# A change to a kernel

A Trainium2 kernel in raw Bass. Each change is traced through the code before it is run; then its result is given, and at the end why.

## The inputs

The reference program's inputs, by name, type and shape:

~~~text
L0_attn_x: float32 [8, 256, 128]
L0_attn_w_kv_down: float32 [128, 128]
L0_attn_w_kv_up: float32 [128, 2048]
L0_attn_w_q: float32 [128, 1024]
L0_attn_w_out: float32 [1024, 128]
L0_ffn_Wqkv: float32 [6, 128, 3072]
L0_ffn_q_scale: float32 [6, 64]
L0_ffn_k_scale: float32 [6, 64]
L0_ffn_Wo: float32 [6, 1024, 128]
L0_ffn_ln_g: float32 [6, 128]
L0_ffn_ln_b: float32 [6, 128]
L0_ffn_W1: float32 [6, 128, 682]
L0_ffn_b1: float32 [6, 682]
L0_ffn_W2: float32 [6, 341, 128]
L0_ffn_b2: float32 [6, 128]
~~~

## The kernel

This version passes the check below. Parts that the changes do not touch are left out, as marked.

~~~python
import itertools
from contextlib import ExitStack
import numpy as np
import concourse.bass as bass
from concourse import mybir
F32 = mybir.dt.float32
BF16 = mybir.dt.bfloat16
F32R = mybir.dt.float32r
ALU = mybir.AluOpType
ACT = mybir.ActivationFunctionType
AX_X = mybir.AxisListType.X
ds = bass.ds
P = 128
NB, T = 8, 256
# ... lines 15 to 17 left out
G, HG = 4, 4
HD = H * D
GW = HG * D
# ... lines 21 to 26 left out
N_SMALL = 4 * HG + 6 + 3
# ... lines 28 to 30 left out
ROOT = 2.0 ** 15
# ... lines 32 to 37 left out
GROUPS = UNITS * G
# ... lines 39 to 53 left out
def constants():
# ... lines 55 to 78 left out
    rot = np.concatenate([cos * scale * (QK_SCALE * ROOT), sin * scale * (QK_SCALE * ROOT), cos / scale * ROOT, sin / scale * ROOT], 1)
    put("rot", np.tile(rot, (HG, 1)))
    return c
def build(nc, x, w_kv_down, w_kv_up, w_q, w_out, Wqkv, q_scale, k_scale, Wo, ln_g, ln_b, W1, b1, W2, b2, const, out):
    with ExitStack() as ctx:
        def sb(name, shape, dt=F32):
            return ctx.enter_context(nc.sbuf_tensor(name, shape, dt))
        def sem(name):
            return ctx.enter_context(nc.semaphore(name))
        consts = sb("consts", [P, NCONST])
        def con(name):
            at, n = CONST[name]
            return consts[:, at:at + n]
        ident = con("ident")
        ident_b = sb("ident_b", [P, P], BF16)
        mask_b = {"causal": sb("mask_causal_b", [P, P], BF16), "local": sb("mask_local_b", [P, 4 * KEYS], BF16)}
        stats = sb("stats", [P, 4, NB * TT])
        xs = sb("xs", [P, NB, T + 1])
        attn = sb("attn", [P, NB, T])
        xh = sb("xh", [P, NB, T])
        x_high = sb("x_high", [P, 2, T], F32R)
        x_low = sb("x_low", [P, 2, T], F32R)
        wdown = sb("wdown", [P, P])
        w_stage = sb("w_stage", [P, 3, GW])
        w_high = sb("w_high", [P, RING, 3, GW], F32R)
        w_low = sb("w_low", [P, RING, 3, GW], F32R)
        wo = sb("wo", [P, HD // P, P])
        w1 = sb("w1", [P, 2 * INNER])
        w2 = sb("w2", [P, 3, P])
        par_rows = sb("par_rows", [NPAR * DEPTH, P])
        pars = sb("pars", [P, NPAR, DEPTH])
        par_rot = sb("par_rot", [P, LG + 2])
        gain = sb("gain", [P, 2])
        gate_bias = sb("gate_bias", [P, 3])
        out_bias = sb("out_bias", [P, 4])
        tabs = sb("tabs", [P, 4, 2, T])
        rot_u = sb("rot_u", [P, 2, 2, T])
        rot_v = sb("rot_v", [P, 2, 2, T])
        sq = sb("sq", [P, 2, 2, T])
        sqs = sb("sqs", [P, 2, T])
        z = sb("z", [P, G, 2, 2, T])
        zqk = sb("zqk", [P, G, 2, 2, T])
        v_sb = sb("v_sb", [P, 2, TT, HD])
        v_late = sb("v_late", [P, 2, TT, HD])
        nm = sb("nm", [P, HG, TT])
        z_rows = z.rearrange("p g a b t -> p (g a b t)").rearrange("p (n c) -> p n c", c=P)
        x_rows, xn_rows = z_rows[:, 0:NB * TT, :], z_rows[:, NB * TT:2 * NB * TT, :]
        probs = sb("probs", [P, HG, 3 * P])
        probs_t = sb("probs_t", [P, HG, 3 * P])
        scored = probs.rearrange("p h c -> p (h c)")[:, 0:HG * 2 * KEYS].rearrange("p (a k r) -> p a k r", a=2, r=KEYS)
        spread = probs_t.rearrange("p h c -> p (h c)")[:, 0:HG * TILES * KEYS].rearrange("p (h s c) -> p h s c", h=HG, s=TILES)
        late_wide = probs.rearrange("p h c -> p (h c)")[:, 2 * T:6 * T].rearrange("p (q a t) -> p q a t", q=2, a=2)
        late_rows = probs_t.rearrange("p h c -> p (h c)")[:, 4 * T:6 * T].rearrange("p (q t) -> p q t", q=2)
        rsum = sb("rsum", [P, HG, TT])
        rrec = sb("rrec", [P, HG, TT])
        yt = sb("yt", [P, HD // P, T])
        xc = sb("xc", [P, T])
        xc2 = sb("xc2", [P, T])
        ln_v = sb("ln_v", [P, T])
        rstd = sb("rstd", [P, T])
        gate = sb("gate", [P, 3, 2 * T])
        hid = sb("hid", [P, 3, 2 * T])
        tiny = sb("tiny", [P, 2])
        hid_flat, gate_flat = (a.rearrange("p c t -> p (c t)") for a in (hid, gate))
        causal_stage = [w_stage] + [a.rearrange("p (j n) -> p j n", j=3) for a in (hid_flat[:, 0:3 * GW], hid_flat[:, 3 * GW:6 * GW], gate_flat[:, 0:3 * GW])]
# ... lines 144 to 152 stand in the diff
        bank = [pair_bank[:, 0, :], pair_bank[:, 1, :]] + [ctx.enter_context(nc.psum_tensor(f"bank{i}", [P, 512], F32)) for i in range(2, 8)]
        B_T, B_M, B_X = bank[2], bank[3], bank[6]
        both = pair_bank[:, :, 0:4 * KEYS].rearrange("p a (k r) -> p a k r", r=KEYS)
        B_S, B_Q, B_K, B_Y, B_N = bank[:4], bank[4], bank[5], bank[6], bank[7]
        names = """const_in const_late x_in0 x_in1 x_in2 x_in3 x_back small_in wkv_down_in cw_in0 cw_in1 cw_in2 cw_in3 wo_in out_dma
            tiny_ready zeros_ready masks_ready mean centred squared var_sum rstd_ln rstd_row xn_ready xnt_done xt_ready xs_ready
            pars_turned pars_ready c_split_high c_high c_split_done cq_high cq_split ck_high ck_split down_done latent_ready
            q_done k_done zq_ready zk_ready v_done v_ready qk_done nm_ready exp_done rrec_ready pn_ready pt_done pt_dve pt_act pv_done
# ... lines 161 to 167 stand in the diff
        S = {n: sem(n) for n in names}
        def after(eng, name, value):
            if not (isinstance(value, int) and value <= 0):
                eng.wait_ge(S[name], value)
        def late_pair(g, has):
            return "s2" in has if g else "post" in has
        def first_batch(step, ph, g):
            step(ph, -1, ("s1",), g, 1)
        def middle(eng, step, ph, behind=None):
            for g in range(G):
                step(ph, 0, ("s1", "s2"), g, 0)
                if behind:
                    behind(g)
            with eng.Fori(0, NB // 2 - 1) as r:
                for odd in (1, 0):
                    for g in range(G):
                        step(ph, 2 * r + 2 - odd, ("s1", "s2", "post"), g, odd)
        def last_batch(step, ph, slot):
            for g in range(G):
                step(ph, NB - 1, ("s2", "post"), g, 1)
                slot(g - G)
        def turn(step, ph, has):
            step(ph, NB, has, 0, 0)
        def stream(slot):
            for s in range(GROUPS):
                slot(s)
        def active(s, first, last):
            return first <= s < last
        def mlp_slot(s, first):
            return s % (2 * G) == first % (2 * G) and first <= s < first + 2 * G * MLPS
        def lays_mask(n):
            return n > 0 and n % (2 * G) != 1
        def masks_laid(n):
            return n - (n + 2 * G - 1) // (2 * G)
        def place(m):
            return (m // LAYER * G + G + m % G) % RING
        def layer_begun(s, at):
            l, k = divmod(s - at, LAYER)
            return l + 1 if k == 0 and 0 <= l < DEPTH - 1 else 0
        W, N, L = UNITS - 1, GROUPS - 1, MLPS - 1
        UP_BANKS, GATE_BANKS, ROW_BANKS = (0, 1, 4), (3, 2, 5), (5, 7, 7, 0)
        block = ctx.enter_context(nc.Block())
        @block.sync
        def _(sp):
            def rows_in(p):
                sp.dma_start(x_rows[:, 2 * TT * p:2 * TT * (p + 1), :], x[2 * p:2 * p + 2, :, :].rearrange("b (t p) c -> p (b t) c", p=P)).then_inc(S[f"x_in{p}"], 16)
            def causal_weights(g):
                cols = slice(g * GW, (g + 1) * GW)
                sp.dma_start(causal_stage[g][:, 0, :], w_q[:, cols]).then_inc(S[f"cw_in{g}"], 16)
                sp.dma_start(causal_stage[g][:, 1:3, :], w_kv_up.rearrange("p (k n) -> p k n", k=2)[:, :, cols]).then_inc(S[f"cw_in{g}"], 16)
            first = CONST["blk"][0]
            rows_in(0)
            sp.dma_start(consts[:, 0:first], const[:, 0:first]).then_inc(S["const_in"], 16)
            causal_weights(0)
            sp.dma_start(wdown[:, :], w_kv_down).then_inc(S["wkv_down_in"], 16)
            causal_weights(1)
            rows_in(1)
            causal_weights(2)
            causal_weights(3)
            rows_in(2)
            rows_in(3)
            sp.dma_start(consts[:, first:NCONST], const[:, first:NCONST]).then_inc(S["const_late"], 16)
            sp.dma_start(wo[:, :, :], w_out.rearrange("(c p) n -> p c n", p=P)).then_inc(S["wo_in"], 16)
            def gate_weights(l):
                sp.dma_start(w1[:, INNER:2 * INNER], W1[ds(l, 1), :, INNER:2 * INNER].rearrange("a p n -> (a p) n")).then_inc(S["w1_gate_in"], 16)
            def up_weights(l):
                sp.dma_start(w1[:, 0:INNER], W1[ds(l, 1), :, 0:INNER].rearrange("a p n -> (a p) n")).then_inc(S["w1_up_in"], 16)
            def down_weights(l):
                row = W2[ds(l, 1), :, :].rearrange("a p n -> (a p) n")
                sp.dma_start(w2[:, 0:2, :], row[0:2 * P, :].rearrange("(c p) n -> p c n", p=P)).then_inc(S["w2_in"], 16)
                sp.dma_start(w2[0:CW[2], 2, :], row[2 * P:INNER, :]).then_inc(S["w2_in"], 16)
            def qkv_weights(l, g):
                row = Wqkv[ds(l, 1), :, :].rearrange("a p (j n) -> (a p) j n", j=3)
                sp.wait_ge(S["split_done"], G * l + g) if l or g else sp.wait_ge(S["c_split_done"], G)
                sp.dma_start(w_stage[:, :, :], row[:, :, g * GW:(g + 1) * GW]).then_inc(S["w_in"], 16)
            def out_weights(l, g):
                row = Wo[ds(l, 1), :, :].rearrange("a (c p) n -> p (a c) n", p=P)
                sp.dma_start(wo[:, 2 * g:2 * g + 2, :], row[:, 2 * g:2 * g + 2, :]).then_inc(S[f"wo_in{g}"], 16)
            gate_weights(0)
            up_weights(0)
            down_weights(0)
            n_small = 0
            def small(dst, src):
                nonlocal n_small
                sp.dma_start(dst, src).then_inc(S["small_in"], 16)
                n_small += 1
            def param_rows(j):
                return par_rows[j * DEPTH:(j + 1) * DEPTH]
            sp.wait_ge(S["zeros_ready"], 2)
            for hh in range(HG):
                for half in range(2):
                    cols, own = slice(32 * hh, 32 * hh + 32), slice(32 * half, 32 * half + 32)
                    small(param_rows(Q1 + half)[:, cols], q_scale[:, own])
                    small(param_rows(K1 + half)[:, cols], k_scale[:, own])
            for c in range(3):
                for at, j in ((0, BA), (INNER, BG)):
                    small(param_rows(j + c)[:, 0:CW[c]], b1[:, at + c * P:at + c * P + CW[c]])
            for src, j in ((ln_g, LG), (ln_b, LB), (b2, B2)):
                small(param_rows(j), src)
            assert n_small == N_SMALL
            for g in range(G):
                qkv_weights(0, g)
            def slot(s):
                if active(s, -3, GROUPS - 3):
                    g, odd = (s + 3) % G, (s + 3) // G % 2
                    cols = slice(g * GW, (g + 1) * GW)
# ... lines 274 to 284 stand in the diff
                    if s + 2 < G:
                        sp.wait_ge(S["qk_done"], HG * (STEPS - G + s + 3))
                    for pair in range(2):
                        for half in range(2):
                            sp.dma_start(zqk[half:P:2, g, :, pair, :], z[64 * pair:64 * pair + 64, g, :, half, :]).then_inc(S[f"z_in{g}"], 16)
                if 0 <= s < G:
                    if s == 0:
                        sp.wait_ge(S["wo_done"], NB + 1)
                    out_weights(0, s)
                for g, at in enumerate((-26, -20, -15, -5)):
                    l = layer_begun(s, LAYER + at)
                    if l:
                        qkv_weights(l, g)
                for g in range(G):
                    l = layer_begun(s, LAYER - 1 + g)
                    if l:
                        sp.wait_ge(S["lwo_done"], s - 1)
                        out_weights(l, g)
                l = layer_begun(s, LAYER + 8)
                if l:
                    sp.wait_ge(S["gate_done"], 3 * PAIRS * l)
                    gate_weights(l)
                l = layer_begun(s, LAYER + 13)
                if l:
                    sp.wait_ge(S["up_done"], 3 * PAIRS * l)
                    up_weights(l)
                l = layer_begun(s, LAYER + 14)
                if l:
                    sp.wait_ge(S["mlp_done"], PAIRS * l)
                    down_weights(l)
            for s in range(FIRST, GROUPS):
                slot(s)
            sp.wait_ge(S["scores_done"], GROUPS)
            sp.dma_start(x_rows[:, :, :], x.rearrange("b (t p) c -> p (b t) c", p=P)).then_inc(S["x_back"], 16)
            for p in range(PAIRS):
                sp.wait_ge(S["rows_ready"], p + 1)
                b0 = 2 * p
                sp.dma_start(out[b0:b0 + 2, :, :].rearrange("b (t p) c -> p (b t) c", p=P),
                             xn_rows[:, TT * b0:TT * b0 + 2 * TT, :]).then_inc(S["out_dma"], 16)
            sp.wait_ge(S["out_dma"], 16 * PAIRS)
        @block.gpsimd
        def _(pool):
            pool.memset(tiny[:, 0:1], 2.0 ** -64).then_inc(S["tiny_ready"], 1)
            pool.wait_ge(S["tiny_ready"], 1)
            pool.memset(tiny[:, 1:2], EPS).then_inc(S["tiny_ready"], 1)
            pool.wait_ge(S["tiny_ready"], 2)
            pool.memset(xs[64:P, :, 0:1], 0.0).then_inc(S["zeros_ready"], 1)
            pool.wait_ge(S["zeros_ready"], 1)
            pool.memset(par_rows[:, :], 0.0).then_inc(S["zeros_ready"], 1)
            pool.memset(v_late[0:WIN, :, 0, :], 0.0).then_inc(S["spread_zero"], 1)
            def high_part(src, r, high):
                pool.tensor_copy(w_high[:, r, :, :], src[:, :, :]).then_inc(S[high], 1)
            def low_part(src, r, high, count, done):
                pool.wait_ge(S[high], count)
                pool.tensor_tensor(w_low[:, r, :, :], src[:, :, :], w_high[:, r, :, :].bitcast(F32), ALU.subtract).then_inc(S[done], 1)
            def normalise(m, idx):
                zs = z[:, m % G, idx, :, :]
                return pool.tensor_tensor(zs, wide(m)[:, idx, :].unsqueeze(1).broadcast_to([P, 2, T]), zs, ALU.mult)
            def rotated(m, idx, prod, mark):
                pool.wait_ge(S[prod], m + 1)
                after(pool, f"z_in{m % G}", 16 * HG * (m // G))
                pool.tensor_tensor(z[:, m % G, idx, :, :], rot_u[:, idx, :, :], rot_v[:, idx, ::-1, :], ALU.add).then_inc(S[mark], 1)
            def split_input(unit, b, odd):
                src = xs[:, b, 0:T]
                pool.tensor_copy(x_high[:, odd, :], src).then_inc(S["x_high_ready"], 1)
                pool.wait_ge(S["x_high_ready"], unit + 1)
                pool.tensor_tensor(x_low[:, odd, :], src, x_high[:, odd, :].bitcast(F32), ALU.subtract).then_inc(S["x_split"], 1)
            def slot(s):
                g = s % G
                one, near = active(s, -4, GROUPS - 4), active(s, -2, GROUPS - 2)
                if s == 0:
                    pool.wait_ge(S["pv_done"], STEPS)
                    pool.memset(spread[:, :, :, :], 0.0).then_inc(S["spread_zero"], 1)
# ... lines 358 to 364 stand in the diff
                    normalise(s + 2, 0).then_inc(S["zn_ready"], 1)
                if one:
                    pool.wait_ge(S["k_square"], s + 5)
                    pool.wait_ge(S["q_square"], s + 5)
                    after(pool, "n_done", s + 4)
                    pool.tensor_tensor(sqs[:, :, :], sq[:, :, 0, :], sq[:, :, 1, :], ALU.add).then_inc(S["sums_ready"], 1)
                    rotated(s + 4, 0, "q_prod", "q_summed")
                if g == 0 and active(s, -4, GROUPS - 8):
                    unit = (s + 8) // G
                    after(pool, "lv_done", G * (unit - 1))
                    after(pool, "mlp_res", (unit - NB) // 2 + 1)
                    if unit < NB:
                        pool.wait_ge(S["v_done"], STEPS)
                        pool.wait_ge(S["xs_ready"], 2 * NB)
                    else:
                        pool.wait_ge(S["lres_done"], unit - NB + 1)
                    split_input(unit, unit % NB, unit % 2)
                for g, (first, second) in enumerate(((-22, -21), (-17, -16), (-7, -6), (-4, -3))):
                    l = layer_begun(s, LAYER + first)
                    if l:
                        pool.wait_ge(S["w_in"], 16 * (G * l + g + 1))
                        pool.wait_ge(S["lv_done"], LAYER * (l - 1) + G * (NB - 1) + g - 1 if g > 1 else LAYER * (l - 1))
                        high_part(w_stage, place(LAYER * l + g), "split_high")
                    l = layer_begun(s, LAYER + second)
                    if l:
                        low_part(w_stage, place(LAYER * l + g), "split_high", G * l + g + 1, "split_done")
            def split_rows(i):
                pool.wait_ge(S["xt_ready"], i // 2 + 1)
                after(pool, "q_done", G * i)
                pool.tensor_copy(x_high[:, 0, :], attn[:, i, :]).then_inc(S["cq_high"], 1)
                pool.wait_ge(S["cq_high"], i + 1)
                pool.tensor_tensor(x_low[:, 0, :], attn[:, i, :], x_high[:, 0, :].bitcast(F32), ALU.subtract).then_inc(S["cq_split"], 1)
            def split_latent(i):
                pool.wait_ge(S["latent_ready"], i // 2 + 1)
                after(pool, "v_done", G * i)
                pool.tensor_copy(x_high[:, 1, :], xh[:, i, :]).then_inc(S["ck_high"], 1)
                pool.wait_ge(S["ck_high"], i + 1)
                pool.tensor_tensor(x_low[:, 1, :], xh[:, i, :], x_high[:, 1, :].bitcast(F32), ALU.subtract).then_inc(S["ck_split"], 1)
            def columns(i):
                pool.wait_ge(S["ck_split"], i + 1)
                pool.wait_ge(S["c_split_done"], G)
                pool.tensor_copy(xs[0:64, i, 0:T], attn[0:64, i, :]).then_inc(S["xs_ready"], 1)
                pool.wait_ge(S["xs_ready"], 2 * i + 1)
                pool.tensor_copy(xs[64:P, i, 1:T + 1], attn[64:P, i, :]).then_inc(S["xs_ready"], 1)
                pool.wait_ge(S["xs_ready"], 2 * i + 2)
            for g in range(G):
                if g == 0:
                    pool.wait_ge(S["cw_in0"], 32)
                    high_part(w_stage, 0, "c_split_high")
                    low_part(w_stage, 0, "c_split_high", 1, "c_split_done")
                else:
                    low_part(causal_stage[g], g, "c_high", g, "c_split_done")
                if g == 0:
                    split_rows(0)
                if g == 1:
                    split_latent(0)
            columns(0)
            for i in range(1, NB):
                split_rows(i)
                split_latent(i)
                columns(i)
            for g in range(G):
# ... lines 427 to 434 left out
        def _(act):
# ... lines 436 to 450 left out
            def exps(n, pair):
                for h in (2 * pair, 2 * pair + 1):
                    act.wait_ge(S["nm_ready"], HG * n + h + 1)
# ... lines 454 to 459 left out
            def pt_out(n, pair):
                for h in PT_ON_ACT:
                    if h // 2 == pair:
                        act.wait_ge(S["pt_done"], HG * n + h + 1)
                        after(act, "pv_done", n)
                        act.activation(probs_t[:, h, 0:PT_COLS], B_S[h][:, 0:PT_COLS], ACT.Copy).then_inc(S["pt_act"], 1)
            def values_out(m):
# ... lines 467 to 471 left out
                act.activation(v_sb[:, odd, :, og * GW:(og + 1) * GW], B_N[:, :].rearrange("p (t n) -> p t n", t=TT), ACT.Copy).then_inc(S["lv_ready"], 1)
            def causal(ph, b, has, g, odd):
# ... lines 474 to 478 left out
                if s1 if g else s2:
# ... lines 480 to 482 left out
                    act.activation(v_sb[:, oo, :, og * GW:(og + 1) * GW], B_N[:, :].rearrange("p (t n) -> p t n", t=TT), ACT.Copy).then_inc(S["v_ready"], 1)
# ... lines 484 to 496 left out
                if s1:
                    act.wait_ge(S["q_done"], n1 + 1)
                    after(act, "qk_done", HG * (n1 + 1 - G))
# ... lines 500 to 509 left out
            def rotary_part(l, idx, part):
                act.wait_ge(S["rot_par_ready"], l + 1)
                j = 2 * idx + part
                for half, c in enumerate((2 * idx, (2 * idx + 1, LG + idx)[part])):
                    m = act.activation(tabs[:, j, half, :], con("rot")[:, j * T:(j + 1) * T], ACT.Copy, scale=par_rot[:, c:c + 1])
                if part == 1:
                    m.then_inc(S[("q_tabs_ready", "k_tabs_ready")[idx]], 1)
            def rotary_tables(l, idx):
                for part in range(2):
                    rotary_part(l, idx, part)
            def squares(m, done, src, idx, mark):
                act.wait_ge(S[done], m + 1)
                after(act, "sums_ready", m)
                act.activation(sq[:, idx, :, :], src[:, :].rearrange("p (a t) -> p a t", a=2), ACT.Square).then_inc(S[mark], 1)
            def spread_out(n):
                act.wait_ge(S["turned"], n + 1)
                after(act, "lpv_done", n)
                tiles = B_T.rearrange("p (h s c) -> p h s c", h=HG, s=TILES)
                for x in range(2):
                    rows = slice(KEYS * x, KEYS * x + KEYS)
                    a = act.activation(spread[rows, :, :, WIN * x:WIN * x + WIN], tiles[rows, :, :, :], ACT.Copy)
                a.then_inc(S["spread_ready"], 1)
            def deviations(w, src):
                act.wait_ge(S["var_done"], w + 1)
                act.activation(ln_v[:, :], src[:, 0:T], ACT.Ln, bias=tiny[:, 1:2]).then_inc(S["ln_var"], 1)
                act.wait_ge(S["ln_var"], w + 1)
                after(act, "xh_raw", w)
                act.activation(rstd[:, :], ln_v[:, :], ACT.Exp, scale=-0.5).then_inc(S["rstd_ready"], 1)
            def gained(w):
                act.wait_ge(S["xh_raw"], w + 1)
                act.activation(xh[:, w % NB, :], xc[:, :], ACT.Identity, bias=gain[:, 1:2], scale=gain[:, 0:1]).then_inc(S["xh_ready"], 1)
            def xc_squares(w):
                act.wait_ge(S["xc_ready"], w + 1)
                after(act, "var_done", w)
                act.activation(xc2[:, :], xc[:, :], ACT.Square).then_inc(S["xc_squared"], 1)
            def lay_masks(n):
                act.wait_ge(S["weights_ready"], n)
                act.activation(pair_bank[:, :, 0:4 * KEYS], mask_b["local"][:, :].unsqueeze(1).broadcast_to([P, 2, 4 * KEYS]), ACT.Copy).then_inc(S["mask_laid"], 1)
            def output_out(n):
                og = n % G
                act.wait_ge(S["lpv_done"], n + 1)
                after(act, "lwo_done", n + 1 - G)
                act.activation(yt[:, 2 * og:2 * og + 2, :], B_T.rearrange("p (c t) -> p c t", c=2), ACT.Copy).then_inc(S["lyt_ready"], 1)
            def gate_out(p, c):
                act.wait_ge(S["gate_done"], 3 * p + c + 1)
                after(act, "hid_ready", 3 * p + c - 2)
                act.activation(gate[0:CW[c], c, :], B_M[0:CW[c], :], ACT.Identity, bias=gate_bias[0:CW[c], c:c + 1]).then_inc(S["gate_ready"], 1)
            def gelus(p):
                act.preload_act_table(ACT.Gelu)
                act.wait_ge(S["gate_ready"], 3 * p + 3)
                act.activation(gate[:, 0:2, :], gate[:, 0:2, :], ACT.Gelu).then_inc(S["gelu_done"], 1)
            def last_gelus(p):
                act.activation(gate[0:CW[2], 2, :], gate[0:CW[2], 2, :], ACT.Gelu).then_inc(S["gelu_done"], 1)
            def slot(s):
                g = s % G
                one, two = active(s, -4, GROUPS - 4), active(s, -3, GROUPS - 3)
                three, four = active(s, 0, GROUPS), active(s, 1, GROUPS + 1)
                normed = g == 0 and active(s, 2 * G, 2 * G + GROUPS)
                if two and s >= 0 and not mlp_slot(s, 17):
                    values_out(s + 3)
                if s == 1:
                    act.wait_ge(S["spread_zero"], 2)
                if four and not mlp_slot(s, 17):
                    spread_out(s - 1)
                if mlp_slot(s, 17):
                    act.preload_act_table_set(LN_EXP)
                if normed:
                    deviations((s - 8) // G, B_M)
                if three:
                    act.wait_ge(S["shifted"], s + 1)
# ... lines 580 to 589 stand in the diff
                early = s % (2 * G) == 1 and active(s, 0, GROUPS - 1)
                if early:
                    lay_masks(s + 1)
                if one:
                    squares(s + 4, "k_prod", B_K, 1, "k_square")
                l = layer_begun(s, LAYER - 4)
                if l:
                    act.wait_ge(S["q_prod"], LAYER * l)
                    rotary_tables(l, 0)
                if g == 3 and active(s, 7, 7 + GROUPS):
                    xc_squares((s - 7) // G)
                if normed and s % (2 * G) == G:
                    gained((s - 8) // G)
                for c in (1, 2):
                    if mlp_slot(s, 13 + c):
                        gate_out((s - 13 - c) // (2 * G), c)
                if active(s, 0, GROUPS - 1) and lays_mask(s + 1) and not early:
                    lay_masks(s + 1)
                l = layer_begun(s, LAYER - 5)
                if l:
                    rotary_scales(l)
                    rotary_part(l, 1, 0)
                if one:
                    squares(s + 4, "lq_done", B_Q, 0, "q_square")
                if s % (2 * G) == 1 and active(s, 9, 9 + GROUPS):
                    gained((s - 9) // G)
                if mlp_slot(s, 13):
                    gate_out((s - 13) // (2 * G), 0)
                l = layer_begun(s, LAYER - 5)
                if l:
                    rotary_part(l, 1, 1)
                if mlp_slot(s, 16):
                    if active(s + 1, -3, GROUPS - 3):
                        values_out(s + 4)
                    gelus((s - 16) // (2 * G))
                    last_gelus((s - 16) // (2 * G))
                l = layer_begun(s, LAYER + 6)
                if l:
                    gains(l)
                l = layer_begun(s, LAYER + 10)
                if l:
                    gate_biases(l)
            def normal(p):
                act.wait_ge(S["rstd_row"], p + 1)
                for t in range(2 * TT * p, 2 * TT * (p + 1)):
                    a = act.activation(xn_rows[:, t, :], xn_rows[:, t, :], ACT.Copy, scale=stats[:, 3, t:t + 1])
                a.then_inc(S["xn_ready"], 1)
            def high_weights(g):
                act.wait_ge(S[f"cw_in{g}"], 32)
                act.activation(w_high[:, g, :, :], causal_stage[g][:, :, :], ACT.Copy).then_inc(S["c_high"], 1)
            squared(0)
            deviation(0)
            normal(0)
            high_weights(1)
            squared(1)
            latents(0)
            high_weights(2)
            deviation(1)
            first_batch(causal, 0, 0)
            high_weights(3)
            first_batch(causal, 0, 1)
            squared(2)
# ... lines 652 to 686 left out
        def _(pe):
# ... lines 688 to 711 left out
            def transpose_probs(n, pair):
                for h in (2 * pair, 2 * pair + 1):
                    pe.wait_ge(S["pn_ready"], HG * n + h + 1)
# ... lines 715 to 738 left out
            def causal(ph, b, has, g, odd):
# ... lines 740 to 750 left out
                if post and s2 and g == 1:
                    pe.wait_ge(S["wo_in"], 16)
                    pe.wait_ge(S["yt_ready"], G * i)
                    if last:
                        pe.wait_ge(S["lv_ready"], 1)
                    project_out(B_N if last else B_Q)
# ... lines 757 to 773 left out
                if s1:
# ... lines 775 to 781 left out
                    for t in range(TT):
                        dst, tokens = B_N[:, t * GW:(t + 1) * GW], slice(t * P, (t + 1) * P)
# ... lines 784 to 822 left out
            def norms(m):
                pe.wait_ge(S["lv_ready"], m + 1)
# ... lines 825 to 827 left out
                for idx in range(2):
                    rows = slice(64 * idx, 64 * idx + 64)
                    mm = pe.matmul(B_N[rows, 0:T], con("blk"), sqs[:, idx, :], start=True, stop=True, tile_position=(0, 64 * idx), skip_group_check=True)
                mm.then_inc(S["n_done"], 1)
            def windows(n, unit, g):
                pe.wait_ge(S[f"z_in{g}"], 16 * HG * (unit + 1))
# ... lines 834 to 851 left out
            def turn_windows(n):
                pe.wait_ge(S["weights_ready"], n + 1)
                after(pe, "lyt_ready", n)
                for h in range(HG):
                    m = pe.transpose(B_T[:, h * P:(h + 1) * P], scored[:, h % 2, 2 * (h // 2):2 * (h // 2) + 2, :].rearrange("p x r -> p (x r)"), ident)
                m.then_inc(S["turned"], 1)
            def weigh_windows(n, unit, g, odd):
                pe.wait_ge(S["lv_ready"], n + 1)
# ... lines 860 to 878 left out
            def values(m, odd):
# ... lines 880 to 882 left out
                after(pe, "ln_done", m)
                for t in range(TT):
                    dst, tokens = B_N[:, t * GW:(t + 1) * GW], slice(t * P, (t + 1) * P)
# ... lines 886 to 889 left out
            def slot(s):
                g = s % G
                one, two = active(s, -4, GROUPS - 4), active(s, -3, GROUPS - 3)
# ... lines 893 to 906 left out
                if two:
# ... lines 908 to 1001 left out
            for h in range(HG):
# ... lines 1003 to 1033 left out
            pe.wait_ge(S["ln_done"], GROUPS)
# ... lines 1035 to 1051 left out
        def _(dve):
# ... lines 1053 to 1076 left out
            def maxima(n, pair):
                for h in (2 * pair, 2 * pair + 1):
                    dve.wait_ge(S["qk_done"], HG * n + h + 1)
# ... lines 1080 to 1084 left out
            def probabilities(n, pair):
                heads = slice(2 * pair, 2 * pair + 2)
                dve.wait_ge(S["exp_done"], HG * n + 2 * pair + 2)
# ... lines 1088 to 1094 left out
            def pt_out(n, pair):
                for h in PT_ON_DVE:
                    if h // 2 == pair:
                        dve.wait_ge(S["pt_done"], HG * n + h + 1)
                        after(dve, "pv_done", n)
                        dve.tensor_copy(probs_t[:, h, 0:PT_COLS], B_S[h][:, 0:PT_COLS]).then_inc(S["pt_dve"], 1)
            def causal(ph, b, has, g, odd):
# ... lines 1102 to 1108 left out
                if post and s2 and g == 1:
                    dve.wait_ge(S["wo_done"], i + 1)
                    dve.tensor_copy(attn[:, ds(b - 1, 1), :].rearrange("p a t -> p (a t)"), (B_Q if s1 else B_N)[:, 0:T]).then_inc(S["res_done"], 1)
# ... lines 1112 to 1115 left out
                if s1:
                    dve.wait_ge(S["k_done"], n1 + 1)
                    after(dve, "qk_done", HG * (n1 + 1 - G))
# ... lines 1119 to 1123 left out
            def spread_out(n):
                dve.wait_ge(S["turned"], n + 1)
                after(dve, "lpv_done", n)
                tiles = B_T.rearrange("p (h s c) -> p h s c", h=HG, s=TILES)
# ... lines 1128 to 1143 left out
                dve.tensor_tensor(scored[:, :, :, :], both, by_block(rrec).unsqueeze(3).broadcast_to([P, 2, 4, KEYS]), ALU.mult).then_inc(S["weights_ready"], 1)
            def rotate(m, idx, src, done, taken, mark):
                dve.wait_ge(S[done], m + 1)
                after(dve, taken, m)
                if m % LAYER == 0:
                    dve.wait_ge(S[("q_tabs_ready", "k_tabs_ready")[idx]], m // LAYER + 1)
                src = src[:, :].rearrange("p (a t) -> p a t", a=2)
                dve.tensor_tensor(rot_u[:, idx, :, :], src, tabs[:, 2 * idx, :, :], ALU.mult)
                dve.tensor_tensor(rot_v[:, idx, :, :], src, tabs[:, 2 * idx + 1, :, :], ALU.mult).then_inc(S[mark], 1)
            def split_input(unit, b, odd):
                src = xs[:, b, 0:T]
                dve.tensor_copy(x_high[:, odd, :], src).then_inc(S["x_high_ready"], 1)
                dve.wait_ge(S["x_high_ready"], unit + 1)
                dve.tensor_tensor(x_low[:, odd, :], src, x_high[:, odd, :].bitcast(F32), ALU.subtract).then_inc(S["x_split"], 1)
            def mlp_residual(p, bankx):
                b = 2 * p % NB
                dve.wait_ge(S["mlp_done"], p + 1)
                for rows, at in ((slice(0, 64), 0), (slice(64, P), 1)):
                    dst = xs[rows, b:b + 2, at:at + T]
                    a = dve.scalar_tensor_tensor(out=dst, in0=bankx[rows, :].rearrange("p (a t) -> p a t", a=2), scalar=out_bias[rows, 0:1], in1=dst, op0=ALU.add, op1=ALU.add)
                a.then_inc(S["mlp_res"], 1)
            def centred_out(w):
                dve.wait_ge(S["xc_done"], w + 1)
                after(dve, "xh_ready", w)
                dve.tensor_copy(xc[:, :], B_M[:, 0:T]).then_inc(S["xc_ready"], 1)
            def normed_out(w):
                dve.wait_ge(S["rstd_ready"], w + 1)
                dve.tensor_tensor(xc[:, :], xc[:, :], rstd[:, :], ALU.mult).then_inc(S["xh_raw"], 1)
            def residual(w):
                b = w % NB
                dve.wait_ge(S["lwo_done"], G * (w + 1))
                for rows, at in ((slice(0, 64), 0), (slice(64, P), 1)):
                    dst = xs[rows, b, at:at + T]
                    a = dve.tensor_tensor(dst, B_X[rows, 0:T], dst, ALU.add)
                a.then_inc(S["lres_done"], 1)
            def hidden_out(p, c, bankx, gelus):
                dve.wait_ge(S["up_done"], 3 * p + c + 1)
                dve.wait_ge(S["gelu_done"], gelus)
                after(dve, "mlp_done", p)
                dve.scalar_tensor_tensor(out=hid[0:CW[c], c, :], in0=bankx[0:CW[c], :], scalar=out_bias[0:CW[c], 1 + c:2 + c],
                                         in1=gate[0:CW[c], c, :], op0=ALU.add, op1=ALU.mult).then_inc(S["hid_ready"], 1)
            def whole(p):
                dve.wait_ge(S["mlp_res"], MLPS - PAIRS + p + 1)
                for rows, at in ((slice(0, 64), 0), (slice(64, P), 1)):
                    a = dve.tensor_tensor(xh[rows, 2 * p:2 * p + 2, :], xs[rows, 2 * p:2 * p + 2, at:at + T], attn[rows, 2 * p:2 * p + 2, :], ALU.add)
                a.then_inc(S["fin_sum"], 1)
            def rows_out(p):
                dve.wait_ge(S["fin_done"], p + 1)
                tiles = slice(2 * TT * p, 2 * TT * (p + 1))
                dve.tensor_tensor(xn_rows[:, tiles, :], bank[ROW_BANKS[p]][:, :].rearrange("p (k c) -> p k c", c=P), x_rows[:, tiles, :], ALU.add).then_inc(S["rows_ready"], 1)
            def out_biases(l):
                dve.tensor_copy(out_bias[:, :], pars[:, B2:B2 + 4, ds(l, 1)].rearrange("p n a -> p (n a)")).then_inc(S["out_bias_ready"], 1)
                dve.wait_ge(S["out_bias_ready"], l + 1)
            def slot(s):
                g = s % G
                one, two, three = active(s, -4, GROUPS - 4), active(s, -3, GROUPS - 3), active(s, 0, GROUPS)
                if mlp_slot(s, 17) and active(s, 1, GROUPS + 1):
                    spread_out(s - 1)
                if mlp_slot(s, 21):
                    mlp_residual((s - 21) // (2 * G), B_M)
                if g == 3 and active(s, 7, 7 + GROUPS):
                    centred_out((s - 7) // G)
                if three:
# ... lines 1207 to 1219 stand in the diff
                if g == 1 and active(s, 5, 5 + GROUPS):
                    residual((s - 5) // G)
                for c in range(3):
                    if mlp_slot(s, 17 + c):
                        p = (s - 17 - c) // (2 * G)
                        hidden_out(p, c, B_M, 2 * p + (2 if c == 2 else 1))
                if one:
                    rotate(s + 4, 0, B_Q, "q_square", "q_summed", "q_prod")
                l = layer_begun(s, LAYER + 15)
                if l:
                    out_biases(l)
            mean(0)
            centred(0)
            variance(0)
            mean(1)
            columns(0)
            centred(1)
            variance(1)
            mean(2)
            first_batch(causal, 0, 0)
            normal(1)
            centred(2)
            first_batch(causal, 0, 1)
            columns(1)
            variance(2)
            mean(3)
            normal(2)
            centred(3)
            first_batch(causal, 0, 2)
            columns(2)
            variance(3)
            normal(3)
            first_batch(causal, 0, 3)
            columns(3)
            dve.wait_ge(S["const_in"], 16)
            dve.tensor_copy(ident_b[:, :], ident).then_inc(S["masks_ready"], 1)
            dve.tensor_copy(mask_b["causal"][:, :], con("mask_causal")).then_inc(S["masks_ready"], 1)
            dve.tensor_copy(mask_b["local"][:, :], con("mask_local")).then_inc(S["masks_ready"], 1)
            dve.wait_ge(S["pars_turned"], 1)
            dve.tensor_copy(pars[:, :, :], B_Y[:, 0:NPAR * DEPTH].rearrange("p (j l) -> p j l", j=NPAR)).then_inc(S["pars_ready"], 1)
            dve.wait_ge(S["pars_ready"], 1)
            out_biases(0)
            middle(dve, causal, 0)
            dve.wait_ge(S["v_done"], STEPS)
            dve.wait_ge(S["xs_ready"], 2 * NB)
            split_input(0, 0, 0)
            last_batch(causal, 0, slot)
            turn(causal, 0, ("post",))
            stream(slot)
            whole(0)
            whole(1)
            normed_out(W - 1)
            residual(W)
            centred_out(W)
            for c in range(3):
                hidden_out(L - 1, c, bank[UP_BANKS[c]], 2 * L - 2 + (2 if c == 2 else 1))
            dve.wait_ge(S["x_back"], 16)
            rows_out(0)
            normed_out(W)
            mlp_residual(L - 1, bank[6])
            last = slice(NB - 2, NB)
            dve.wait_ge(S["lres_done"], UNITS)
# ... lines 1282 to 1298 left out
def kernel(**inputs):
# ... lines 1300 to 1304 left out
    for name, ranges in (("L0_ffn_Wqkv", 2),):
        a = arrays[f"in_{name}"].copy()
        for k in range(ranges):
            part = a[..., k * HD:(k + 1) * HD].reshape(*a.shape[:-1], G, HG, 2, D // 2)
# ... lines 1309 to 1315 left out
~~~

## The check

Each version is built for the chip and then run in the instruction-level simulator with its race detector on. The run must end, and the outputs must be finite and agree with the reference within bounds. A version can fail by a data race, a semaphore race, a deadlock, NaN or inf, wrong values, a read of memory that it has not written, or a refusal by the build. The simulator fills memory that was never written with NaN and refuses most reads of bytes that still belong to an earlier tile.

## Change 1, to the kernel above

~~~diff
--- before.py
+++ after.py
@@ -144,9 +144,9 @@
         early_wide = gate_flat[:, 0:4 * T].rearrange("p (q a t) -> p q a t", q=2, a=2)
         early_rows = gate_flat[:, 4 * T:6 * T].rearrange("p (q t) -> p q t", q=2)
         def ln_n(m):
-            return (late_rows if m >= G else early_rows)[:, 0, :]
+            return rinv(m)
         def rinv(m):
-            return (late_rows if m >= G else early_rows)[:, 1, :]
+            return (late_rows if m >= G else early_rows)[:, m % 2, :]
         def wide(m):
             return (late_wide if m >= G else early_wide)[:, m % 2, :, :]
         pair_bank = ctx.enter_context(nc.psum_tensor("pair_bank", [P, 2, 512], F32))
@@ -161,7 +161,7 @@
             yt_ready wo_done res_done fin_sum fin_done rows_ready rest_sum""".split()
         names += """spread_zero w_in split_high split_done rot_par_ready q_tabs_ready k_tabs_ready gain_ready gate_bias_ready out_bias_ready
             x_high_ready x_split lk_done lq_done lv_done k_prod q_prod k_square q_square sums_ready k_summed q_summed
-            n_done ln_done rinv_ready bound_ready wide_in zn_ready z_in0 z_in1 z_in2 z_in3 lv_ready v_late_in0 v_late_in1 v_late_in2 v_late_in3
+            n_done ln_done rinv_ready bound_ready wide_in0 wide_in1 zn_ready z_in0 z_in1 z_in2 z_in3 lv_ready v_late_in0 v_late_in1 v_late_in2 v_late_in3
             scores_done mask_laid top_ready shifted raised sum_ready part_ready weights_ready turned spread_ready lpv_done lyt_ready
             wo_in0 wo_in1 wo_in2 wo_in3 lwo_done lres_done xc_done xc_ready xc_squared var_done ln_var rstd_ready xh_raw xh_ready
             w1_gate_in w1_up_in w2_in gate_done gate_ready gelu_done up_done hid_ready mlp_done mlp_res""".split()
@@ -274,11 +274,11 @@
                     sp.wait_ge(S["lv_ready"], s + 4)
                     sp.dma_start(v_late[WIN:P, odd, :, cols], v_sb[0:P - WIN, odd, :, cols]).then_inc(S[f"v_late_in{g}"], 16)
                     sp.dma_start(v_late[0:WIN, odd, 1, cols], v_sb[P - WIN:P, odd, 0, cols]).then_inc(S[f"v_late_in{g}"], 16)
-                    sp.wait_ge(S["bound_ready"], s + 4)
+                    sp.wait_ge(S["rinv_ready"], s + 4)
                     after(sp, "zn_ready", s + 2)
                     for idx in range(2):
                         for k in range(2):
-                            sp.dma_start(wide(s + 3)[k:P:2, idx, :], rinv(s + 3)[64 * idx:64 * idx + 64, :]).then_inc(S["wide_in"], 16)
+                            sp.dma_start(wide(s + 3)[k:P:2, idx, :], rinv(s + 3)[64 * idx:64 * idx + 64, :]).then_inc(S[f"wide_in{(s + 3) % 2}"], 16)
                 if active(s, -2, GROUPS - 2):
                     g = (s + 2) % G
                     sp.wait_ge(S["zn_ready"], s + 3)
@@ -358,7 +358,7 @@
                 if one:
                     rotated(s + 4, 1, "k_prod", "k_summed")
                 if near:
-                    pool.wait_ge(S["wide_in"], 16 * HG * (s + 3))
+                    pool.wait_ge(S[f"wide_in{s % 2}"], 16 * HG * ((s + 2) // 2 + 1))
                     pool.wait_ge(S["k_summed"], s + 3)
                     normalise(s + 2, 1)
                     pool.wait_ge(S["q_summed"], s + 3)
@@ -580,10 +580,10 @@
                     act.activation(both, both, ACT.Exp).then_inc(S["raised"], 1)
                 if two:
                     m = s + 3
-                    act.wait_ge(S["n_done"], m + 1)
+                    act.wait_ge(S["bound_ready"], m + 1)
+                    after(act, f"wide_in{m % 2}", 16 * HG * (m // 2))
                     act.activation(ln_n(m), B_N[:, 0:T], ACT.Ln, bias=tiny[:, 0:1], scale=LNS).then_inc(S["ln_done"], 1)
                     act.wait_ge(S["ln_done"], m + 1)
-                    after(act, "wide_in", 16 * HG * m)
                     act.activation(rinv(m), ln_n(m), ACT.Exp, scale=-0.5).then_inc(S["rinv_ready"], 1)
                 if four:
                     output_out(s - 1)
@@ -1207,13 +1207,13 @@
                     shift_windows(s)
                 if one:
                     rotate(s + 4, 1, B_K, "lk_done", "k_summed", "k_prod")
+                if two:
+                    dve.wait_ge(S["n_done"], s + 4)
+                    dve.tensor_scalar(B_N[:, 0:T], B_N[:, 0:T], 1e-24, None, ALU.max).then_inc(S["bound_ready"], 1)
                 if g == 0 and active(s, 8, 8 + GROUPS):
                     normed_out((s - 8) // G)
                 if three:
                     weigh_down(s)
-                if two:
-                    dve.wait_ge(S["rinv_ready"], s + 4)
-                    dve.tensor_scalar(rinv(s + 3), rinv(s + 3), 1e12 / ROOT, None, ALU.min).then_inc(S["bound_ready"], 1)
                 if s == 0:
                     dve.wait_ge(S["wo_done"], NB + 1)
                     dve.tensor_copy(attn[:, NB - 1, :], B_Y[:, 0:T]).then_inc(S["res_done"], 1)
~~~

### Trace

1. The diff, in order.
   - `ln_n(m)` becomes `rinv(m)`, and `rinv(m)` becomes row `m % 2` of `early_rows` (gate columns 1024:1536) or `late_rows` (probs_t columns 1024:1536).
   - Semaphore `wide_in` becomes `wide_in0` and `wide_in1`.
   - Sync waits for `rinv_ready` instead of `bound_ready`, and its four DMAs count on `wide_in{(s+3)%2}`.
   - Pool waits for `wide_in{s%2}` at `16*HG*((s+2)//2+1)`.
   - ScalarE waits for `bound_ready` before Ln, and its wide_in wait moves ahead of Ln.
   - VectorE clamps `B_N[:, 0:T]` in place with max 1e-24, after the K rotate and before `normed_out` and `weigh_down`. The later min on `rinv` is gone.

2. Counts. One group adds 4 × 16 = 64 to its parity's semaphore.
   - Pool, s=-2: m=2+s=0, `wide_in0` ≥ 64, the first group. s=-1: m=1, `wide_in1` ≥ 64. s=0: m=2, `wide_in0` ≥ 128. Mid trip s=19: m=21, `wide_in1` ≥ 64·11, from groups 1,3..21, eleven of them. Last trip s=GROUPS-3: m=N, and groups of its parity up to m number m//2+1.
   - ScalarE, m=0 and 1: value 0, skipped. m=2: `wide_in0` ≥ 64. m=5: `wide_in1` ≥ 128, from groups 1 and 3.
   - For odd and even m, `s%2`, `(s+2)%2` and the sync's `(s+3)%2` for the same m agree. The counts are right.

3. Can a wait be met by the wrong DMA increments? Two DMA groups in flight on one semaphore would make an intermediate value meaningless, as the Trainium skill says under "Why a DMA increments its semaphore by 16 and not by 1". Group m+2 is the next on the same semaphore. Sync issues it after `zn_ready` ≥ m+1 (s+3=m+2, `s + 2`=m+1). That count means normalise(m) ended, so Pool's wait on m had passed. On ScalarE, group m's DMAs need `rinv_ready` m+1, which comes after the wait for m-2. Within a group only the full 64 is awaited. No semaphore race.

4. Row reuse. Ln(m) writes row m%2, last read by the DMAs of m-2. The moved `after(act, f"wide_in{m % 2}", ...)` stands before Ln, so those reads are over. Group m-1's DMAs may still run, but they read the other row. Exp in place follows `act.wait_ge(S["ln_done"], m + 1)`. DMA(m) follows `rinv_ready` m+1, issued by the Exp itself. VectorE no longer touches these bytes.

5. Switch to the late region. m=4 is at s=1, row 0 of `late_rows`. ScalarE passed `spread_zero` 2 in that slot, and Pool raised that after `pv_done` STEPS, so the causal probs_t is dead. `late_wide` DMAs hang from `rinv_ready` 5, after the same wait. On the early side, the gate region is overwritten first by `gate_out` at s=13. By then ScalarE has waited at m=4 and m=5 for groups 0..3, both parities.

6. Wide buffer. `wide(m)` is rewritten for m+2 only after `zn_ready` m+1; this gate stays. Closed.

7. B_N ownership. Does the in-place clamp meet another engine in bank 7? PE's `norms(m)` waits `lv_ready` m+1, so `values_out(m)` has read the bank. VectorE waits `n_done` m+1, ScalarE's Ln waits `bound_ready` m+1, and PE's next `values` has `after(pe, "ln_done", m)`, which for m+1 needs Ln(m) finished. The chain is serial over the bank: PE, VectorE, ScalarE, PE. At m=0 the last causal copy from B_N (`res_done`) is earlier in VectorE's own stream; PE's wait for it lies in lines left out and is not altered.

8. Legality. `tensor_scalar` takes one fp32 PSUM input, writes an fp32 PSUM output and has an immediate. VectorE may read and write PSUM with 4-byte dtypes. Its write leaves the has_written bits alone, and the next norms matmul uses `start=True`. All 256 columns on both 64-row halves were written by the two norms matmuls.

9. Values. The old bound was rinv ≤ 1e12/ROOT. LNS is not printed; if it is ROOT² = 2^30, n=1e-24 gives 1.07e-15 inside Ln, and Exp(-0.5·) gives 3.05e7 = 1e12/32768. The bias 2^-64 = 5.4e-20 is negligible there. Norms of ordinary size are untouched. Values hold.

10. Deadlock, VectorE side. The wait on `n_done` s+4 now precedes `normed_out` and `weigh_down(s)`. Could norms(s+3) wait behind something that needs `weights_ready` s+1? PE's `turn_windows(s)` needs it, and also `after(pe, "lyt_ready", n)` with n=s, raised by `output_out(s-1)`, which stands after Ln(s+3) on ScalarE. The old Ln waited `n_done` s+4, so the passing order already has norms(s+3) before turn_windows(s) for s ≥ 1. `lay_masks(s+1)` also follows that Ln, so windows(s+1) with a laid mask comes later too. `normed_out` feeds `gained`, likewise after Ln in ScalarE's slot.

11. Deadlock, ScalarE side. Ln(s+3) now needs VectorE past `rotate(s + 4, 1, B_K, ...)`, hence `lk_done` s+5 and `k_summed` s+4. Everything before that, up to `shift_windows(s)`, was already required by ScalarE's `shifted` wait. `k_summed` s+4 is from Pool's slot s-1. K tables for a new layer are made at LAYER-5, one slot before the rotate at LAYER-4, and are ready. The Q tables, made after Ln at LAYER-4, are needed only by the later Q rotate.

12. Could lk(s+4) stand on PE behind an instruction that needs ScalarE's work after Ln in slot s, such as the output projection on `lyt_ready` s? PE's slot order is in lines left out. The rotate comes before `weigh_down(s)` on VectorE, so lk(s+4) precedes `turn_windows(s)`. The place of the projection relative to lk is not shown, so this stays open and no printed line makes a cycle.

13. First trips s=-3..-1: `three` is off, so the clamp sits just after the rotate, where the min almost sat, and waits only for `n_done` 1, 2, 3. From s=GROUPS-3 on, `two` is off on all engines; `bound_ready` and `ln_done` both end at GROUPS, which matches `pe.wait_ge(S["ln_done"], GROUPS)`.

14. Weighing. Rows, wide slots, semaphore parity and bank 7 all close. The riskiest new access is VectorE's write to B_N between PE and ScalarE, closed by the waits on `n_done`, `bound_ready` and `ln_done`. The remaining risk is a cycle through PE's unseen order in step 12, which would be a deadlock; steps 10 and 11 exclude the visible forms. The forecast is a pass.

Verdict before the run: it passes the check (chance of passing: 83 in 100).

### Result

The version passed the check. It also gave the right result on a Trainium2 chip.

## Why change 1 passed

A near version failed with a semaphore race:

~~~text
SemaphoreRace: SP (I-118) increments semaphore 187:wide_in from 64 to 80 and is not ordered after Pool (I-3114)'s wait for it >= 64, which can be met by SP (I-110) (incremented it to 16), SP (I-111) (incremented it to 32), SP (I-112) (incremented it to 48), SP (I-113) (incremented it to 64) and also by SP (I-111) (incremented it to 32), SP (I-112) (incremented it to 48), SP (I-113) (incremented it to 64) and this update: on hardware the wait may pass after either.
~~~

From that version to this one:

~~~diff
--- before.py
+++ after.py
@@ -162,5 +162,5 @@
         names += """spread_zero w_in split_high split_done rot_par_ready q_tabs_ready k_tabs_ready gain_ready gate_bias_ready out_bias_ready
             x_high_ready x_split lk_done lq_done lv_done k_prod q_prod k_square q_square sums_ready k_summed q_summed
-            n_done ln_done rinv_ready bound_ready wide_in zn_ready z_in0 z_in1 z_in2 z_in3 lv_ready v_late_in0 v_late_in1 v_late_in2 v_late_in3
+            n_done ln_done rinv_ready bound_ready wide_in0 wide_in1 zn_ready z_in0 z_in1 z_in2 z_in3 lv_ready v_late_in0 v_late_in1 v_late_in2 v_late_in3
             scores_done mask_laid top_ready shifted raised sum_ready part_ready weights_ready turned spread_ready lpv_done lyt_ready
             wo_in0 wo_in1 wo_in2 wo_in3 lwo_done lres_done xc_done xc_ready xc_squared var_done ln_var rstd_ready xh_raw xh_ready
@@ -279,5 +279,5 @@
                     for idx in range(2):
                         for k in range(2):
-                            sp.dma_start(wide(s + 3)[k:P:2, idx, :], rinv(s + 3)[64 * idx:64 * idx + 64, :]).then_inc(S["wide_in"], 16)
+                            sp.dma_start(wide(s + 3)[k:P:2, idx, :], rinv(s + 3)[64 * idx:64 * idx + 64, :]).then_inc(S[f"wide_in{(s + 3) % 2}"], 16)
                 if active(s, -2, GROUPS - 2):
                     g = (s + 2) % G
@@ -359,5 +359,5 @@
                     rotated(s + 4, 1, "k_prod", "k_summed")
                 if near:
-                    pool.wait_ge(S["wide_in"], 16 * HG * (s + 3))
+                    pool.wait_ge(S[f"wide_in{s % 2}"], 16 * HG * ((s + 2) // 2 + 1))
                     pool.wait_ge(S["k_summed"], s + 3)
                     normalise(s + 2, 1)
@@ -582,5 +582,5 @@
                     m = s + 3
                     act.wait_ge(S["bound_ready"], m + 1)
-                    after(act, "wide_in", 16 * HG * (m - 1))
+                    after(act, f"wide_in{m % 2}", 16 * HG * (m // 2))
                     act.activation(ln_n(m), B_N[:, 0:T], ACT.Ln, bias=tiny[:, 0:1], scale=LNS).then_inc(S["ln_done"], 1)
                     act.wait_ge(S["ln_done"], m + 1)
~~~

The weak place is the overlap of two DMA groups. ScalarE's wait before the work of group m now covers only group m-2, so SP may issue group m while group m-1 is in flight; `after(sp, "zn_ready", s + 2)` releases it once normalise(m-2) is done. The original kernel was protected by `after(act, "wide_in", 16 * HG * m)` before Exp, which let no group start until all earlier ones had landed.

The near version had the overlap with one counter, through `after(act, "wide_in", 16 * HG * (m - 1))`. Its message shows Pool's wait for 64 being met by I-110 to I-113, or by I-111 to I-113 plus I-118; likely group 0, and a DMA of group 1. Pool could then read `wide(0)` with one DMA not landed.

The passing version counts on `S[f"wide_in{(s + 3) % 2}"]`. Groups m and m+1 use different semaphores, and m+2 returns to the first only at `zn_ready` m+1, after Pool's wait for m has passed.

The rule comes from the message, and the Trainium skill's DMA page agrees: two DMAs in flight on one semaphore can fill each other's count. The same parity picks the row in `rinv(m)`, so Ln(m) spares the row that group m-1 still reads.

The trace in hindsight. The forecast was right. Step 3 decided it: group m+2 is "the next on the same semaphore" and needs `zn_ready` m+1. Step 2's counts recount correctly: 64 at s=-2 and s=-1, 128 at s=0, 64·11 at s=19. Steps 4 and 6 close the rows and wide slots.

Step 9 rested on a guessed LNS, since its value is left out; the pass shows only that results stay in bounds. Step 12 left PE's slot order open; the finished run settles that no cycle exists. Step 7 likewise left PE's wait for the last causal copy unseen, and the run reported no race there.

To carry over. When a change lets a second group of DMAs start before the first is awaited, check that groups in flight together count on separate semaphores where a wait counts only the first of them, and that the next group on each semaphore is issued only after every wait for the previous one has passed, or after all the increments that those waits count.
